# Gated cross-attention followed by a routed low-rank feed-forward layer

A Trainium2 kernel in raw Bass, and a series of changes to it. Each change is traced through the code, then its result is given.

The kernel first normalises `x` and forms query and key units with a seven-product block scheme, which the sync engine stores to `qk_units` in DRAM. It then walks `G` = 16 groups of four steps: the tensor engine computes scores, attention and output tiles, the scalar and vector engines split operands into high and low parts, and GPSIMD adds bias and mask and forms remainders. `acc` starts from the normalised rows and receives the output tiles of groups 0 to 14 through `add_out`; those of group 15 come from `late_banks` in `x1`. The tanh gate scales the rows through `gated_rstd` and the `wo` weights, and `plus_x` adds the original rows from `x_again`, a buffer that is loaded twice, before the feed-forward part. Every hand-off between engines is a counted semaphore wait.

## The inputs

The reference program's inputs, by name, type and shape:

~~~text
x: float32 [8, 128, 512]
ctx_4096: float32 [8, 128, 512]
mask_BxSxS2_bk0: bool [8, 128, 128]
g_xattn: float32 [1]
g_ffn: float32 [1]
L0_xattn_position_bias: float32 [32, 128, 128]
L0_xattn_ln_weight: float32 [512]
L0_xattn_w_q: float32 [4096, 512]
L0_xattn_w_k: float32 [4096, 512]
L0_xattn_w_v: float32 [4096, 512]
L0_xattn_w_out: float32 [512, 4096]
L0_ffn_base_W: float32 [512, 512]
L0_ffn_base_b: float32 [512]
L0_ffn_router_W: float32 [15, 512]
L0_ffn_router_b: float32 [15]
L0_ffn_A: float32 [8, 16, 512]
L0_ffn_B: float32 [8, 512, 16]
L0_ffn_expert_map: int32 [15]
~~~

## The kernel

This version passes the check below. Parts that the changes do not touch are left out, as marked.

~~~python
from contextlib import ExitStack
import concourse.bass as bass
from concourse import mybir
F32 = mybir.dt.float32
F32R = mybir.dt.float32r
U8 = mybir.dt.uint8
I32 = mybir.dt.int32
ALU = mybir.AluOpType
ACT = mybir.ActivationFunctionType
AX = mybir.AxisListType
P = 128
B, S, D = 8, 128, 512
H, DH = 32, 128
DC = D // P
HALVES = 2
BH = B // HALVES
TH = BH * S
G = H // 2
UNITS = 4 * G
JOBS = 2 * G
PLAIN = 2
NR, E, R = 15, 8, 16
ER = E * R
RW = ER + 16
LN_EPS = 1e-5
RMS_EPS = 1e-5
LORA_SCALE = 2.0
MASKED = 2.0 ** 100
B11, B21, B12, B22 = 0, 1, 2, 3
X_KEPT = {B11: 0, B21: 1, B22: 2}
T1, T2, T3, T4 = 0, 1, 2, 3
A11, A12, S1, S2, S3, S4, A22, A21 = range(8)
def build(nc, x, ctxT, mask, g_xattn, g_ffn, bias, lnw, wqk, wv, wo, baseT, base_b, loraR, router_b,
          lora_B, expert_map, qk_units, out):
    with ExitStack() as ctx:
        def psum(name, shape):
            return ctx.enter_context(nc.psum_tensor(name, shape, F32))
        def sem(name):
            return ctx.enter_context(nc.semaphore(name))
        def sb(name, shape, dt=F32):
            return ctx.enter_context(nc.sbuf_tensor(name, shape, dt))
        c_hi, c_lo = sb("c_hi", [P, 4, 2, TH], F32R), sb("c_lo", [P, 4, 2, TH], F32R)
        acc = sb("acc", [P, B, D])
        bias_sb = sb("bias_sb", [P, 2, S])
        maskneg = sb("maskneg", [P, B, S])
        mask8 = sb("mask8", [P, B, S], U8)
        row_bc = sb("row_bc", [P, D])
        ident = sb("ident", [P, P])
        valid = sb("valid", [P, B])
        negmean, norm_scale = sb("negmean", [P, 2, BH]), sb("norm_scale", [P, 2, BH])
        negmax, rowsum = sb("negmax", [P, BH]), sb("rowsum", [P, BH])
        rinv, rscale = sb("rinv", [P, BH]), sb("rscale", [P, BH])
        gate = sb("gate", [P, 2])
        tgate = sb("tgate", [P, 2])
        half_neg = sb("half_neg", [P, BH])
        bn6 = sb("bn6", [P, 2, BH, 6])
        mv = sb("mv", [P, 2, BH, 2])
        rstd_in, rstd = sb("rstd_in", [P, 2, BH]), sb("rstd", [P, 2, BH])
        rms_in, rms_r = sb("rms_in", [P, 2, BH]), sb("rms_r", [P, 2, BH])
        rb_bc = sb("rb_bc", [P, NR])
        emap = sb("emap", [P, NR], I32)
        emap_f = sb("emap_f", [P, NR])
# ... lines 63 to 72 left out
        with ExitStack() as first_phase:
            def sb_a(name, shape, dt=F32):
                return first_phase.enter_context(nc.sbuf_tensor(name, shape, dt))
# ... lines 76 to 93 left out
        v_hi0, v_lo0 = sb("v_hi0", [P, DC, 2 * DH], F32R), sb("v_lo0", [P, DC, 2 * DH], F32R)
        o_raw = sb("o_raw", [P, 2, D])
        qk = sb("qk", [P, 2, 2, 2 * TH], F32R)
        o_hi, o_lo = sb("o_hi", [P, 2, 2, D], F32R), sb("o_lo", [P, 2, 2, D], F32R)
        v_hi1, v_lo1 = sb("v_hi1", [P, DC, 2 * DH], F32R), sb("v_lo1", [P, DC, 2 * DH], F32R)
        bm, bms = sb("bm", [P, BH, S]), sb("bms", [P, BH, S])
        small_s, s_sb = sb("small_s", [P, BH, S]), sb("s_sb", [P, BH, S])
        p_exp, p_norm = sb("p_exp", [P, BH, S]), sb("p_norm", [P, BH, S])
        y_ring = sb("y_ring", [P, 2, D])
        spare = sb("spare", [P, D])
        base_raw = sb("base_raw", [P, DC, D])
        x_again = sb("x_again", [P, BH, D])
        w_loraB_hi, w_loraB_lo = sb("w_loraB_hi", [P, D], F32R), sb("w_loraB_lo", [P, D], F32R)
        gated_rstd = sb("gated_rstd", [P, 2, BH])
        v_hi, v_lo = [v_hi0, v_hi1], [v_lo0, v_lo1]
        picked = spare[:, 0:BH * E * NR].rearrange("p (i e n) -> p i e n", i=BH, e=E)
        Sb = psum("Sb", [P, BH, 2, S])
        Ab = psum("Ab", [P, BH, 2, S])
        Kb = psum("Kb", [P, D])
        Vb = psum("Vb", [P, 2, 2 * DH])
        QP = psum("QP", [P, TH])
        Ob = psum("Ob", [P, D])
        ld_w0 = [sem("ld_w0a"), sem("ld_w0b")]
        ld_w = [sem("ld_w0"), sem("ld_w1")]
        ld_c = [[sem(f"ld_c{k}_{c}") for c in range(2)] for k in range(4)]
        ld_x = [sem("ld_xA"), sem("ld_xB")]
# ... lines 120 to 123 left out
        ld_base, ld_lora, ld_loraB = sem("ld_base"), sem("ld_lora"), sem("ld_loraB")
        ld_x2 = [sem("ld_x2A"), sem("ld_x2B")]
        st = [sem(f"st{i}") for i in range(4)]
        stored = [sem("stored0"), sem("stored1")]
# ... lines 128 to 135 left out
        m_done = {i: sem(f"m{i}_done") for i in range(1, 8)}
        u1_done, u2_done, u3_done = sem("u1_done"), sem("u2_done"), sem("u3_done")
        c11_done, c12_done, c22_done = sem("c11_done"), sem("c12_done"), sem("c22_done")
        unit_hi_done = [sem(f"unit_hi_done{i}") for i in range(4)]
        unit_lo_done = [sem(f"unit_lo_done{i}") for i in range(4)]
        bn_done, stats_done, ms_done = sem("bn_done"), sem("stats_done"), sem("ms_done")
        rstd_done, rms_done = sem("rstd_done"), sem("rms_done")
        mean_done, scale_done, centred_done = sem("mean_done"), sem("scale_done"), sem("centred_done")
        hidden_done, xn_done, xt_psum, xev_done = (sem(n) for n in ("hidden_done", "xn_done", "xt_psum", "xev_done"))
        x_hi_done, x_lo_done = sem("x_hi_done"), sem("x_lo_done")
        tanh_done, mask_done, valid_done = sem("tanh_done"), sem("mask_done"), sem("valid_done")
        wv_hi_done, wv_lo_done = sem("wv_hi_done"), sem("wv_lo_done")
        wo_gated, gated_done = sem("wo_gated"), sem("gated_done")
        wo_hi_done, wo_lo_done = sem("wo_hi_done"), sem("wo_lo_done")
        scores_done, pt_done, pv_done = sem("scores_done"), sem("pt_done"), sem("pv_done")
        p_hi_done, a_hi_done, p_lo_done, a_lo_done = (sem(n) for n in (
            "p_hi_done", "a_hi_done", "p_lo_done", "a_lo_done"))
        small_s_done, small_a_done, exp_done = sem("small_s_done"), sem("small_a_done"), sem("exp_done")
        bm_done, bms_done, a_rest_done = sem("bm_done"), sem("bms_done"), sem("a_rest_done")
        s_done, max_done, rinv_done, rscale_done, norm_done = (sem(n) for n in (
            "s_done", "max_done", "rinv_done", "rscale_done", "norm_done"))
        v_done, v_hi_done, v_lo_done = sem("v_done"), sem("v_hi_done"), sem("v_lo_done")
        o_done, acc_done = sem("o_done"), sem("acc_done")
        f_w_hi, f_w_lo = sem("f_w_hi"), sem("f_w_lo")
        f_u, f_x1, f_bn, f_mv = sem("f_u"), sem("f_x1"), sem("f_bn"), sem("f_mv")
        f_stat, f_rstd, f_y = sem("f_stat"), sem("f_rstd"), sem("f_y")
        f_yt, f_yhi, f_ylo = sem("f_yt"), sem("f_yhi"), sem("f_ylo")
# ... lines 163 to 166 left out
        def reached(eng, s, n):
            if not isinstance(n, int) or n > 0:
                eng.wait_ge(s, n)
        def f32(ap):
            return ap.bitcast(F32)
        def tok(j):
            return slice(j * S, (j + 1) * S)
        def flat(t):
            names = "abcd"[:len(t.shape) - 1]
            return t.ap().rearrange(f"p {' '.join(names)} -> p ({' '.join(names)})")
        X = [flat(Sb)[:, 0:D], flat(Sb)[:, D:2 * D]]
        Y = flat(Ab)[:, 0:D]
        Z = [flat(Ab)[:, D:2 * D], Kb[:, :]]
# ... lines 180 to 183 left out
        def w_loaded(n):
            return w_raw[:, n % 2, :, :].rearrange("p (a b) n -> p a (b n)", b=2)[:, 0::3, :]
        R11, R21, R12, R22 = range(4)
        plain_bank = [[X[0], Z[0], Ob[:, :], QP[:, :]], [X[1], Y, Z[1], flat(Vb)]]
        def J(n):
            return n + 1 - PLAIN
        def x_columns(t, j):
            b = tok(j % BH)
            return t[:, 0:2, :, b].rearrange("p k c n -> p (k c) n") if j < BH else t[:, 2, :, b]
        def x_columns_psum(j):
            chunks = xT_bank.rearrange("p (c n) -> p c n", c=DC)
            return chunks if j < BH else chunks[:, 2:4, :]
# ... lines 196 to 199 left out
        def by_batch(ap):
            return ap.rearrange("p (b k) -> p b k", b=BH)
        def c_tile(t, j, c):
            return t[:, 2 * (j // BH) + c // 2, c % 2, tok(j % BH)]
        def c_columns(t, j):
            half = t[:, 2 * (j // BH):2 * (j // BH) + 2, :, tok(j % BH)]
            return half.rearrange("p k c n -> p (k c) n")
        xn_at = [xn[:, i, :] for i in range(4)]
        yT_bank = [QP[:, :], Kb[:, :]]
        RL = [flat(Vb)[:, 0:2 * RW].rearrange("p (i n) -> p i n", i=2),
# ... lines 210 to 212 left out
        FIRST_LATE = 2 * UNITS - B
# ... lines 214 to 217 left out
        LORA_V = 0
        @block.sync
        def _(sp):
# ... lines 221 to 227 left out
            def store(i, n):
                sp.wait_ge(unit_lo_done[i], n + 1)
                sp.dma_start(qk_units[4 * (n % G) + i, :, n // G, :], f32(unit_out[:, i, :])).then_inc(st[i], 16)
            def load_wv(g):
                reached(sp, wv_lo_done, g)
                sp.dma_start(v_raw[:, :, :], wv[g, :, :, :]).then_inc(ld_wv, 16)
            def load_wo(g):
                reached(sp, wo_lo_done, g)
                sp.dma_start(o_raw[:, :, :], wo[g, :, :, :]).then_inc(ld_o, 16)
            def load_bias(g, p):
                reached(sp, bm_done, 4 * g + p - 1)
                sp.dma_start(bias_sb[:, p, :], bias[2 * g + p, :, :]).then_inc(ld_bias[p], 16)
# ... lines 240 to 246 left out
            for h in range(HALVES):
                sp.dma_start(acc[:, BH * h:BH * h + BH, :], x[:, BH * h:BH * h + BH, :]).then_inc(ld_x[h], 16)
            sp.dma_start(mask8[:, :, :], mask).then_inc(ld_mask, 16)
            sp.dma_start(row_bc[:, :], lnw.broadcast_to([P, D])).then_inc(ld_lnw, 16)
# ... lines 251 to 287 left out
            def load_unit(t, parity):
                sp.wait_ge(scores_done, t - 1)
                sp.dma_start(f32(qk[:, parity, :, :]), qk_units[t, :, :, :]).then_inc(ld_qk[parity], 16)
            def group(g):
                first, last = (isinstance(g, int) and g == n for n in (0, G - 1))
                for s in range(4):
                    if first and s == 2:
                        for i in range(4):
                            sp.wait_ge(st[i], 16 * JOBS)
                    if not (last and s >= 2):
                        load_unit(4 * g + s + 2, s % 2)
                    if s == 2 and not (isinstance(g, int) and g >= G - 2):
                        load_wv(g + 2)
                    if s == 2 and isinstance(g, int) and g == G - 2:
                        sp.wait_ge(wv_lo_done, G)
                        sp.dma_start(v_raw[:, :, 0:RW], loraR).then_inc(ld_lora, 16)
                    if s == 2 and not last:
                        load_bias(g + 1, 0)
                    if s == 3 and not last:
                        load_wo(g + 1)
                        load_bias(g + 1, 1)
                    if s == 3 and last:
                        sp.wait_ge(wo_lo_done, G)
                        sp.dma_start(o_raw[:, 0, :], lora_B).then_inc(ld_loraB, 16)
                    if isinstance(g, int) and g == G - 2 and s == 0:
                        sp.wait_ge(f_u, BH)
                        sp.dma_start(x_again[:, :, :], x[:, BH:B, :]).then_inc(ld_x2[1], 16)
                    if first and s == 3:
                        sp.dma_start(base_raw[:, :, :], baseT).then_inc(ld_base, 16)
                        sp.dma_start(x_again[:, :, :], x[:, 0:BH, :]).then_inc(ld_x2[0], 16)
            for g in range(2):
                group(g)
            with sp.Fori(2, G - 2) as g:
                group(g)
            for g in range(G - 2, G):
                group(g)
            for j in range(B):
                sp.wait_ge(f_out, j + 1)
                sp.dma_start(out[:, j, :], out_ring[j % 2]).then_inc(stored[j % 2], 16)
            for done in stored:
                sp.wait_ge(done, 16 * (B // 2))
        @block.gpsimd
        def _(pool):
            pool.memset(ident[:, :], 0.0).then_inc(ident_zero, 1)
            pool.memset(half_neg[:, :], -0.5).then_inc(consts_done, 1)
            pool.iota(eidx[:, :], pattern=[[1, E]], base=0, channel_multiplier=0).then_inc(consts_done, 1)
            pool.wait_ge(ident_zero, 1)
            pool.affine_select(out=ident[:, :], in_=ident[:, :], compare_op=ALU.not_equal, fill=1.0,
                               base=0, pattern=[[-1, P]], channel_multiplier=1).then_inc(ident_done, 1)
# ... lines 337 to 345 left out
            def layernorm_root(h):
                pool.wait_ge(stats_done, 3 * h + 1)
                pool.tensor_tensor(rstd[:, h, :], rstd_in[:, h, :], half_neg[:, :], ALU.pow).then_inc(rstd_done, 1)
            def rms_root(h):
                pool.wait_ge(stats_done, 3 * h + 3)
                pool.tensor_tensor(rms_r[:, h, :], rms_in[:, h, :], half_neg[:, :], ALU.pow).then_inc(rms_done, 1)
            def x_sum_lo(k):
                pool.wait_ge(t_hi_done[k], 2)
                pool.tensor_tensor(t_lo[:, k, :, :], stage[:, xt_at[k], :, :], f32(t_hi[:, k, :, :]),
                                   ALU.subtract).then_inc(t_lo_done[k], 1)
# ... lines 356 to 363 left out
            def bias_and_mask(g, s):
# ... lines 365 to 372 left out
                pool.tensor_tensor(bm[:, :, :], maskneg[:, half * BH:(half + 1) * BH, :],
                                   one.broadcast_to([P, BH, S]), ALU.add).then_inc(bm_done, 1)
            def a_remainder(u, half, p):
                reached(pool, a_lo_done, u)
# ... lines 377 to 380 left out
            def late_low(n, dst, src, hi):
                pool.wait_ge(f_w_hi, n + 1)
                pool.tensor_tensor(dst, src, f32(hi), ALU.subtract).then_inc(f_w_lo, 1)
            def step(g, s, q):
                t = 4 * g + s
                first, last = (isinstance(g, int) and g == n for n in (0, G - 1))
                reached(pool, s_done, t)
                pool.wait_ge(small_s_done, t + 1)
                pool.wait_ge(bm_done, t + 1)
                pool.tensor_tensor(bms[:, :, :], bm[:, :, :], small_s[:, :, :], ALU.add).then_inc(bms_done, 1)
                if not (first and t < 2):
                    a_remainder(t - 2, ((s - 2) % 4) // 2, s % 2)
                if not (last and s == 3):
                    bias_and_mask(g + (s == 3), (s + 1) % 4)
                if s == 1 and not last:
                    split_wv_lo(g + 1, 1 - q)
                if s == 2:
                    split_wo_lo(g, q)
                if last and s < 2:
                    late_low(s, w_base_lo[:, 2 * s:2 * s + 2, :], base_raw[:, 2 * s:2 * s + 2, :],
                             w_base_hi[:, 2 * s:2 * s + 2, :])
                if last and s == 3:
                    late_low(2, v_lo[LORA_V][:, :, 0:RW], v_raw[:, :, 0:RW], v_hi[LORA_V][:, :, 0:RW])
# ... lines 404 to 430 left out
            def late_root(r):
                h, pair = r // 2, slice(2 * (r % 2), 2 * (r % 2) + 2)
                pool.wait_ge(f_stat, r + 1)
                pool.tensor_tensor(rstd[:, h, pair], rstd_in[:, h, pair], half_neg[:, 0:2], ALU.pow).then_inc(f_rstd, 1)
            a_remainder(UNITS - 2, 1, 0)
            late_root(0)
# ... lines 437 to 440 left out
            for j in range(B):
                if j == 2:
                    late_root(2)
                    late_root(3)
                pool.wait_ge(f_x1, j + 1)
                reached(pool, f_out, j - 1)
                if j < 2:
                    pool.wait_ge(exp_done, UNITS)
                    pool.wait_ge(bms_done, UNITS)
                pool.tensor_tensor(x1b[j % 2], acc[:, j, :], row_bc[:, :], ALU.add).then_inc(f_x1b, 1)
        @block.scalar
        def _(act):
            def high(dst, src, done):
                act.activation(dst, src, ACT.Copy).then_inc(done, 1)
            def context_hi(k, c):
                act.wait_ge(ld_c[k][c], 16)
                high(c_hi[:, k, c, :], stage[:, k, c, :], c_hi_done[k])
# ... lines 458 to 511 left out
                act.wait_ge(c22_done, J(n))
                unit_hi(R22, n, C22)
            def c21_hi(n):
                act.wait_ge(m_done[4], J(n))
                unit_hi(R21, n, X[n % 2])
            def centred(j):
                h, i = j // BH, j % BH
                act.wait_ge(mean_done, h + 1)
                act.activation(acc[:, j, :], acc[:, j, :], ACT.Identity,
                               bias=negmean[:, h, i:i + 1]).then_inc(centred_done, 1)
            def hidden(j):
                h, i = j // BH, j % BH
                act.wait_ge(gated_done, 1)
                act.wait_ge(xn_done, j + 1)
                act.activation(acc[:, j, :], acc[:, j, :], ACT.Identity,
                               scale=gated_rstd[:, h, i:i + 1]).then_inc(hidden_done, 1)
            def x_evict(j):
                act.wait_ge(xt_psum, j + 1)
                if j == 0:
                    for k in range(4):
                        act.wait_ge(c_lo_done[k], 2)
                    act.wait_ge(t_lo_done[T4], 1)
                act.activation(c_columns(stage, j), xT_bank.rearrange("p (c n) -> p c n", c=DC),
                               ACT.Copy).then_inc(xev_done, 1)
                high(x_columns(x_hi, j), x_columns_psum(j), x_hi_done)
            def x_sum_hi(k, m):
                act.wait_ge(xt_done, {T1: 1, T3: 2, T2: 3, T4: 4}[k])
                act.wait_ge(m_done[m], J(G - 1))
                high(t_hi[:, k, :, :], stage[:, xt_at[k], :, :], t_hi_done[k])
            def split_wv_hi(g, q):
                act.wait_ge(ld_wv, 16 * (g + 1))
                reached(act, v_done, 4 * g - 4)
                high(v_hi[q][:, :, :], v_raw[:, :, :], wv_hi_done)
            def split_wo_hi(g, q):
                act.wait_ge(ld_o, 16 * (g + 1))
                act.wait_ge(tanh_done, 1)
                act.activation(o_raw[:, :, :], o_raw[:, :, :], ACT.Identity,
                               scale=tgate[:, 0:1]).then_inc(wo_gated, 1)
                act.wait_ge(wo_gated, g + 1)
                reached(act, o_done, 8 * g - 8)
                high(o_hi[:, q, :, :], o_raw[:, :, :], wo_hi_done)
            def small_scores(u):
                act.wait_ge(scores_done, u + 1)
                reached(act, bms_done, u)
                if isinstance(u, int) and u == 0:
                    act.wait_ge(c12_done, J(JOBS - 1))
                act.activation(small_s[:, :, :], Sb[:, :, 1, :], ACT.Copy).then_inc(small_s_done, 1)
            def attention_hi(u, half, p):
                act.wait_ge(pv_done, u + 1)
                high(by_batch(A_hi[:, half, p, :]), Ab[:, :, 0, :], a_hi_done)
            def small_attention(u):
# ... lines 563 to 580 left out
            def late_high(dst, src):
                high(dst, src, f_w_hi)
            def step(g, s, q):
                t = 4 * g + s
                first, last = (isinstance(g, int) and g == n for n in (0, G - 1))
                if not (first and t < 2):
                    attention_hi(t - 2, ((s - 2) % 4) // 2, s % 2)
                small_scores(t)
                if not (first and t < 2):
                    small_attention(t - 2)
                if not (first and t < 1):
                    probs_hi(t - 1)
                exponentials(t)
                if not (last and s == 3):
                    v_piece_hi(t + 1, (s + 1) % 4)
                if s == 0 and not last:
                    split_wv_hi(g + 1, 1 - q)
                if s == 1:
                    split_wo_hi(g, q)
                if last and s == 0:
                    act.wait_ge(ld_base, 16)
                if last and s < 2:
                    late_high(w_base_hi[:, 2 * s:2 * s + 2, :], base_raw[:, 2 * s:2 * s + 2, :])
                if last and s == 2:
                    act.wait_ge(ld_lora, 16)
                    late_high(v_hi[LORA_V][:, :, 0:RW], v_raw[:, :, 0:RW])
# ... lines 607 to 630 left out
            for n in range(PLAIN, JOBS + 1):
# ... lines 632 to 666 left out
                if n == 3:
                    act.wait_ge(ld_gate, 32)
                    act.activation(tgate[:, :], gate[:, :], ACT.Tanh).then_inc(tanh_done, 1)
                if n == 23:
                    split_wv_hi(0, 0)
# ... lines 672 to 684 left out
            def y_hi(j):
                act.wait_ge(f_yt, j + 1)
                if j == 0:
                    act.wait_ge(v_done, UNITS)
                high(c_columns(c_hi, j), yT_bank[j % 2].rearrange("p (c n) -> p c n", c=DC), f_yhi)
            def route_exp(h):
# ... lines 691 to 714 left out
        def _(dve):
            def low(dst, src, hi, done):
                dve.tensor_tensor(dst, src, f32(hi), ALU.subtract).then_inc(done, 1)
# ... lines 718 to 738 left out
            def weight_sums(n):
                w = w_raw[:, n % 2, :, :]
                dve.wait_ge(ld_w[n % 2], 16 * ((n + 1) // 2))
                dve.tensor_tensor(w[:, S1, :], w[:, A21, :], w[:, A22, :], ALU.add).then_inc(s_add, 1)
                dve.tensor_tensor(w[:, S3, :], w[:, A11, :], w[:, A21, :], ALU.subtract).then_inc(s_add, 1)
                dve.wait_ge(s_add, 4 * J(n) - 3)
# ... lines 745 to 750 left out
            def c11(n):
# ... lines 752 to 754 left out
                if n == PLAIN:
                    dve.wait_ge(unit_lo_done[R22], n)
                dve.tensor_tensor(C11, Y, U1[:, :], ALU.add).then_inc(c11_done, 1)
            def c22(n):
                dve.wait_ge(m_done[5], J(n))
                dve.wait_ge(u3_done, J(n))
                dve.wait_ge(unit_lo_done[R12], n)
                dve.tensor_tensor(C22, Z[n % 2], U3[:, :], ALU.add).then_inc(c22_done, 1)
            def c12(n):
                dve.wait_ge(m_done[3], J(n))
                dve.wait_ge(u2_done, J(n))
                dve.wait_ge(unit_lo_done[R22], n + 1)
                dve.tensor_tensor(C12, Z[n % 2], U2[:, n % 2, :], ALU.add).then_inc(c12_done, 1)
            def unit_lo(i, n, src):
                dve.wait_ge(unit_hi_done[i], n + 1)
                low(unit_half(i, n, 1), by_batch(src), unit_half(i, n, 0), unit_lo_done[i])
            def layernorm_stats(h):
                dve.wait_ge(ld_x[h], 16)
                for i in range(BH):
                    dve.bn_stats(bn6[:, h, i, :], acc[:, BH * h + i, :]).then_inc(bn_done, 1)
                for i in range(BH):
                    dve.wait_ge(bn_done, 2 * BH * h + i + 1)
                    dve.bn_aggr(mv[:, h, i, :], bn6[:, h, i, :]).then_inc(bn_done, 1)
                dve.wait_ge(bn_done, 2 * BH * (h + 1))
                dve.tensor_scalar(rstd_in[:, h, :], mv[:, h, :, 1], LN_EPS, None, ALU.add).then_inc(stats_done, 1)
                dve.tensor_scalar(negmean[:, h, :], mv[:, h, :, 0], -1.0, None, ALU.mult).then_inc(mean_done, 1)
            def norm_scales(h):
                dve.wait_ge(rms_done, h + 1)
                dve.tensor_tensor(norm_scale[:, h, :], rstd[:, h, :], rms_r[:, h, :], ALU.mult).then_inc(scale_done, 1)
            def rms_stats(h):
                dve.wait_ge(rstd_done, h + 1)
                dve.tensor_tensor(rms_in[:, h, :], mv[:, h, :, 1], rstd[:, h, :], ALU.mult).then_inc(ms_done, 1)
                dve.wait_ge(ms_done, h + 1)
                dve.tensor_tensor(rms_in[:, h, :], rms_in[:, h, :], rstd[:, h, :], ALU.mult).then_inc(stats_done, 1)
                dve.wait_ge(stats_done, 3 * h + 2)
                dve.tensor_scalar(rms_in[:, h, :], rms_in[:, h, :], RMS_EPS, None, ALU.add).then_inc(stats_done, 1)
            def normed(j):
                h, i = j // BH, j % BH
# ... lines 793 to 798 left out
                reached(dve, xt_psum, j - 3)
                dve.scalar_tensor_tensor(out=xn_at[j % BH], in0=acc[:, j, :], scalar=norm_scale[:, h, i:i + 1],
                                         in1=row_bc[:, :], op0=ALU.mult, op1=ALU.mult).then_inc(xn_done, 1)
            def x_tile_lo(j):
                dve.wait_ge(x_hi_done, j + 1)
                low(x_columns(x_lo, j), x_columns_psum(j), x_columns(x_hi, j), x_lo_done)
            def x_sum(k, a, b, before):
                dve.wait_ge(xev_done, B)
                reached(dve, xt_done, before)
                dve.tensor_tensor(stage[:, xt_at[k], :, :], stage[:, a, :, :], stage[:, b, :, :],
                                  ALU.subtract).then_inc(xt_done, 1)
            def x_sum_lo(k):
                dve.wait_ge(t_hi_done[k], 2)
                low(t_lo[:, k, :, :], stage[:, xt_at[k], :, :], t_hi[:, k, :, :], t_lo_done[k])
            def gated_scales():
                dve.wait_ge(tanh_done, 1)
                dve.wait_ge(rstd_done, 2)
                dve.tensor_scalar(gated_rstd[:, :, :], rstd[:, :, :], tgate[:, 0:1], None,
                                  ALU.mult).then_inc(gated_done, 1)
            def mask_valid():
                dve.wait_ge(ld_mask, 16)
                dve.tensor_reduce(valid[:, :], mask8[:, :, :], AX.X, ALU.max).then_inc(valid_done, 1)
            def mask_negative():
                dve.tensor_scalar(maskneg[:, :, :], mask8[:, :, :], 1.0, MASKED, ALU.subtract,
                                  ALU.mult).then_inc(mask_done, 1)
            chained = [0]
            def tick(ins):
                chained[0] += 1
                ins.then_inc(f_chain, 1)
                dve.wait_ge(f_chain, chained[0])
            def gated_base_b():
                dve.wait_ge(ld_bb, 16)
                dve.wait_ge(tanh_done, 1)
                dve.tensor_scalar(row_bc[:, :], row_bc[:, :], tgate[:, 1:2], None, ALU.mult).then_inc(f_tb, 1)
            def router_constants():
                dve.wait_ge(ld_small, 32)
# ... lines 835 to 841 left out
            def scores(u):
                reached(dve, exp_done, u)
                dve.wait_ge(bms_done, u + 1)
                dve.tensor_tensor(s_sb[:, :, :], Sb[:, :, 0, :], bms[:, :, :], ALU.add).then_inc(s_done, 1)
                dve.wait_ge(s_done, u + 1)
                dve.tensor_reduce(negmax[:, :], s_sb[:, :, :], AX.X, ALU.max, negate=True).then_inc(max_done, 1)
            def attention_lo(u, half, p):
                dve.wait_ge(a_rest_done, u + 1)
                dve.tensor_tensor(by_batch(A_lo[:, half, p, :]), Ab[:, :, 0, :], by_batch(a_rest[:, :]),
                                  ALU.add).then_inc(a_lo_done, 1)
            def normalise(u, half):
                dve.wait_ge(exp_done, u + 1)
                dve.reciprocal(rinv[:, :], rowsum[:, :]).then_inc(rinv_done, 1)
                dve.wait_ge(rinv_done, u + 1)
                dve.tensor_tensor(rscale[:, :], rinv[:, :], valid[:, half * BH:(half + 1) * BH],
                                  ALU.mult).then_inc(rscale_done, 1)
                dve.wait_ge(rscale_done, u + 1)
                reached(dve, pt_done, u)
                scale = rscale[:, :].rearrange("p (b o) -> p b o", o=1).broadcast_to([P, BH, S])
                dve.tensor_tensor(p_norm[:, :, :], p_exp[:, :, :], scale, ALU.mult).then_inc(norm_done, 1)
            def probs_lo(u):
                dve.wait_ge(p_hi_done, u + 1)
                low(P_hl[:, :, 1, :], by_batch(QP[:, :]), P_hl[:, :, 0, :], p_lo_done)
# ... lines 865 to 867 left out
            def add_out(n, j, bank):
                dve.wait_ge(o_done, n + 1)
                dve.tensor_tensor(acc[:, j, :], bank[:, :], acc[:, j, :], ALU.add).then_inc(acc_done, 1)
            def step(g, s, q):
                t = 4 * g + s
                first, last = (isinstance(g, int) and g == n for n in (0, G - 1))
                if isinstance(g, int) and g == 0 and s == 3:
                    dve.wait_ge(hidden_done, B)
                if not first:
                    add_out(2 * t - 8, (2 * s) % B, Ob)
                scores(t)
                if not (first and t < 2):
                    attention_lo(t - 2, ((s - 2) % 4) // 2, s % 2)
                if not (first and t < 1):
                    probs_lo(t - 1)
                if not first:
                    add_out(2 * t - 7, (2 * s + 1) % B, Kb)
                if not (last and s == 3):
                    v_piece_lo(t + 1, (s + 1) % 4)
                normalise(t, s // 2)
# ... lines 888 to 917 left out
            for n in range(PLAIN, JOBS + 1):
# ... lines 919 to 947 left out
                    norm_scales(0)
                    rms_stats(1)
                if n == 6:
                    norm_scales(1)
                if 5 <= n < 5 + B:
                    normed(n - 5)
                if n == 14:
                    x_sum(T1, B12, B11, 0)
                    x_sum(T3, B22, B12, 1)
                if n == 15:
                    x_sum(T2, B22, B11, 2)
                    x_sum(T4, B21, B22, 3)
                if n == 16:
                    gated_scales()
                if n == 17:
                    mask_valid()
                    mask_negative()
                if n == 18:
                    gated_base_b()
                    router_constants()
                if n > PLAIN:
                    c12(n - 1)
                    unit_lo(R12, n - 1, C12)
            def plus_x(j, added):
                dve.wait_ge(ld_x2[j // BH], 16)
                dve.wait_ge(acc_done, added)
                dve.tensor_tensor(acc[:, j, :], acc[:, j, :], x_again[:, j % BH, :], ALU.add).then_inc(f_u, 1)
            for s in range(4):
                step(0, s, 0)
            for s in range(4):
                step(1, s, 1)
                plus_x(s, s + 1)
            dve.wait_ge(f_u, BH)
            with dve.Fori(2, G - 2, 2) as g:
                for q in range(2):
                    for s in range(4):
                        step(g + q, s, q)
            for s in range(4):
                dve.wait_ge(f_u, BH + s)
                step(G - 2, s, 0)
                plus_x(BH + s, B * (G - 2) if s == 3 else B * (G - 4) + BH + s + 1)
            dve.wait_ge(f_u, B)
            for s in range(4):
                step(G - 1, s, 1)
            def x1(j):
                dve.wait_ge(o_done, FIRST_LATE + j + 1)
                dve.wait_ge(acc_done, FIRST_LATE - B + j + 1)
                dve.tensor_tensor(acc[:, j, :], late_banks[j], acc[:, j, :], ALU.add).then_inc(f_x1, 1)
            def x1_spread(j):
                dve.wait_ge(f_x1, j + 1)
                dve.bn_stats(bn6[:, j // BH, j % BH, :], acc[:, j, :]).then_inc(f_bn, 1)
            def x1_stats(j):
                dve.wait_ge(f_bn, j + 1)
                dve.bn_aggr(mv[:, j // BH, j % BH, :], bn6[:, j // BH, j % BH, :]).then_inc(f_mv, 1)
            def x1_tile(j):
                x1(j)
                x1_spread(j)
            def x1_pair_stats(r):
                x1_stats(2 * r)
                x1_stats(2 * r + 1)
                dve.wait_ge(f_mv, 2 * r + 2)
                h, pair = r // 2, slice(2 * (r % 2), 2 * (r % 2) + 2)
                dve.tensor_scalar(rstd_in[:, h, pair], mv[:, h, pair, 1], LN_EPS, None, ALU.add).then_inc(f_stat, 1)
            def y(j):
                h, i = j // BH, j % BH
                if i % 2 == 0:
                    dve.wait_ge(f_rstd, j // 2 + 1)
                reached(dve, f_yt, j - 1)
                dve.tensor_scalar(y_ring[:, j % 2, :], acc[:, j, :], mv[:, h, i, 0:1], rstd[:, h, i:i + 1],
                                  ALU.subtract, ALU.mult).then_inc(f_y, 1)
            def y_lo(j):
                dve.wait_ge(f_yhi, j + 1)
                low(c_columns(c_lo, j), yT_bank[j % 2].rearrange("p (c n) -> p c n", c=DC),
                    c_columns(c_hi, j), f_ylo)
            def logits(h):
                for k in range(2):
                    dve.wait_ge(f_rl, 2 * h + k + 1)
                    bc = rb_bc[:, :].rearrange("p (a n) -> p a n", a=1).broadcast_to([P, 2, NR])
                    tick(dve.tensor_tensor(lg[:, 2 * k:2 * k + 2, :], RL[k][:, :, ER:ER + NR], bc, ALU.add))
                tick(dve.tensor_reduce(lmax[:, :], lg[:, :, :], AX.X, ALU.max))
                top = lmax[:, :].rearrange("p (b o) -> p b o", o=1).broadcast_to([P, BH, NR])
                dve.tensor_tensor(lg[:, :, :], lg[:, :, :], top, ALU.subtract).then_inc(f_lg, 1)
            def route(h):
                dve.wait_ge(f_exp, h + 1)
                tick(dve.tensor_reduce(lsum[:, :], le[:, :, :], AX.X, ALU.add))
                tick(dve.reciprocal(lrec[:, :], lsum[:, :]))
                inv = lrec[:, :].rearrange("p (b o) -> p b o", o=1).broadcast_to([P, BH, NR])
                tick(dve.tensor_tensor(probs[:, :, :], le[:, :, :], inv, ALU.mult))
                for i in range(BH):
                    ins = dve.max(top8[:, i, :], probs[:, i, :])
                tick(ins)
                for i in range(BH):
                    ins = dve.match_replace(rest[:, i, :], top8[:, i, :], probs[:, i, :], 0.0)
                tick(ins)
                tick(dve.tensor_tensor(chosen[:, :, :], probs[:, :, :], rest[:, :, :], ALU.subtract))
                sel = chosen[:, :, :].rearrange("p i (a n) -> p i a n", a=1).broadcast_to([P, BH, E, NR])
                one = onehot[:, :, :].rearrange("p (a e) n -> p a e n", a=1).broadcast_to([P, BH, E, NR])
                tick(dve.tensor_tensor(picked, sel, one, ALU.mult))
                tick(dve.tensor_reduce(we[:, :, :], picked, AX.X, ALU.add))
                reached(dve, f_hwt, h)
                dve.wait_ge(pt_done, UNITS)
                for i in range(BH):
                    w = we[:, i, :].rearrange("p (e o) -> p e o", o=1).broadcast_to([P, E, R])
                    ins = dve.tensor_tensor(hw[:, i, :].rearrange("p (e r) -> p e r", e=E),
                                            RL[i // 2][:, i % 2, 0:ER].rearrange("p (e r) -> p e r", e=E), w, ALU.mult)
                ins.then_inc(f_hw, 1)
# ... lines 1054 to 1056 left out
            def result(j):
                dve.wait_ge(f_base, j + 1)
                dve.wait_ge(f_x1b, j + 1)
                reached(dve, stored[j % 2], 16 * (j // 2))
                dve.scalar_tensor_tensor(out=out_ring[j % 2], in0=base_bank[j % BH], scalar=tgate[:, 1:2],
                                         in1=x1b[j % 2], op0=ALU.mult, op1=ALU.add).then_inc(f_out, 1)
            x1_tile(0)
            x1_tile(1)
            x1_pair_stats(0)
            attention_lo(UNITS - 2, 1, 0)
            x1_tile(2)
            y(0)
            y(1)
            x1_tile(3)
            x1_pair_stats(1)
            y_lo(0)
            y_lo(1)
            y(2)
            y(3)
            y_lo(2)
            y_lo(3)
            probs_lo(UNITS - 1)
            logits(0)
            route(0)
            attention_lo(UNITS - 1, 1, 1)
            hw_lo(0)
            x1_tile(4)
            x1_tile(5)
            x1_pair_stats(2)
            x1_tile(6)
            y(4)
            y(5)
            x1_tile(7)
            x1_pair_stats(3)
# ... lines 1091 to 1106 left out
        def _(pe):
# ... lines 1108 to 1225 left out
            def late_out(j):
                out_tile(FIRST_LATE + j, G - 1, j, 1, late_banks[j])
# ... lines 1228 to 1258 left out
            def y_transpose(j):
                pe.wait_ge(f_y, j + 1)
                reached(pe, f_ylo, j - 1)
                if j == 0:
                    pe.wait_ge(p_lo_done, UNITS - 1)
                if j == 1:
                    pe.wait_ge(acc_done, FIRST_LATE)
                if j == BH:
                    pe.wait_ge(f_x1, B)
                for c in range(DC):
                    last = pe.transpose(yT_bank[j % 2][:, c * P:(c + 1) * P], y_ring[:, j % 2, c * P:(c + 1) * P],
                                        ident[:, :])
                last.then_inc(f_yt, 1)
            def step(g, s, q):
                t = 4 * g + s
                first, last = (isinstance(g, int) and g == n for n in (0, G - 1))
                scores(t, g, s)
                if last and s == 3:
                    out_tile(FIRST_LATE - 1, g - 1, 7, 1 - q, Kb[:, :])
                    transpose_probs(t - 1)
                    late_out(0)
                    pe.wait_ge(v_lo_done, UNITS)
                    late_out(1)
                    apply_probs(t - 1, 1, 0, 4 * g + 4)
                    late_out(2)
                    late_out(3)
                    y_transpose(0)
                    y_transpose(1)
                    return
                v, gv, i, qv = t + 1, g + (s == 3), (s + 1) % 4, 1 - q if s == 3 else q
                v_tile(v, gv, i, 0, qv)
                if not first:
                    out_tile(2 * t - 7, g - 1, 2 * s + 1, 1 - q, Kb[:, :])
                if not (first and t < 1):
                    transpose_probs(t - 1)
                v_tile(v, gv, i, 1, qv)
                if s == 3:
                    out_tile(2 * t - 6, g, 0, q, Ob[:, :])
                elif not first:
                    out_tile(2 * t - 6, g - 1, 2 * s + 2, 1 - q, Ob[:, :])
                if not (first and t < 1):
                    u_half, u_p = ((s - 1) % 4) // 2, (s - 1) % 2
                    u_g4 = 4 * (g if s > 0 else g - 1)
                    apply_probs(t - 1, u_half, u_p, u_g4 + 2 * u_half + 2)
# ... lines 1303 to 1331 left out
            def lora_and_router(h, k):
                pe.wait_ge(f_w_lo, 3)
                reached(pe, f_hw, h)
                if h == 0:
                    pe.wait_ge(f_x1, BH)
                for i in (2 * k, 2 * k + 1):
                    j = BH * h + i
# ... lines 1339 to 1344 left out
            def base(j):
                i = j % BH
                pe.wait_ge(f_w_lo, 2)
                if j == 0:
                    pe.wait_ge(s_done, UNITS)
                    pe.wait_ge(small_s_done, UNITS)
                if j == 2:
                    pe.wait_ge(a_lo_done, UNITS)
                reached(pe, f_out, j - BH + 1)
                for c in range(DC):
# ... lines 1355 to 1377 left out
            hw_transpose(0)
            pe.wait_ge(p_lo_done, UNITS)
            late_out(4)
            pe.wait_ge(f_hwlo, 1)
# ... lines 1382 to 1404 left out
_INPUTS = ["x", "ctxT", "mask", "g_xattn", "g_ffn", "bias", "lnw", "wqk", "wv", "wo", "baseT", "base_b",
           "loraR", "router_b", "lora_B", "expert_map"]
def kernel(x, ctx_4096, mask_BxSxS2_bk0, g_xattn, g_ffn, L0_xattn_position_bias, L0_xattn_ln_weight,
# ... lines 1408 to 1412 left out
    def by_chunk(w):
        return np.asarray(w).reshape(-1, DC, P).transpose(2, 1, 0)
    def heads(w, n):
        return np.asarray(w).reshape(H // n, n * DH, DC, P).transpose(0, 3, 2, 1)
    def head_pairs(w):
        a = heads(w, 1).reshape(G, 2, P, 2, 2 * DH)
        return np.stack([a[:, 0, :, 0], a[:, 0, :, 1], a[:, 1, :, 1], a[:, 1, :, 0]], axis=2)
    def token_blocks(c):
        return by_chunk(c).reshape(P, 2, 2, HALVES, TH).transpose(0, 3, 1, 2, 4).reshape(P, 4, 2, TH)
# ... lines 1422 to 1442 left out
    args = [nc.dram_tensor(n, given[n].shape, mybir.dt.from_np(given[n].dtype), kind="ExternalInput").ap()
            for n in _INPUTS]
    args.append(nc.dram_tensor("qk_units", (UNITS, P, 2, 2 * TH), F32, kind="Internal").ap())
    args.append(nc.dram_tensor("out", (P, B, D), F32, kind="ExternalOutput").ap())
# ... lines 1447 to 1450 left out
~~~

## The check

Each version is built for the chip and then run in the instruction-level simulator with its race detector on. The run must end, and the outputs must be finite and agree with the reference within bounds. A version can fail by a data race (a PSUM bank conflict among them), a semaphore race, a deadlock, NaN or inf, wrong values, a read of memory that it has not written, or a refusal by the build. The simulator fills memory that was never written with NaN and refuses most reads of bytes that still belong to an earlier tile.

## Change 1, to the kernel above

~~~diff
--- before.py
+++ after.py
@@ -104,7 +104,6 @@
         base_raw = sb("base_raw", [P, DC, D])
         x_again = sb("x_again", [P, BH, D])
         w_loraB_hi, w_loraB_lo = sb("w_loraB_hi", [P, D], F32R), sb("w_loraB_lo", [P, D], F32R)
-        gated_rstd = sb("gated_rstd", [P, 2, BH])
         v_hi, v_lo = [v_hi0, v_hi1], [v_lo0, v_lo1]
         picked = spare[:, 0:BH * E * NR].rearrange("p (i e n) -> p i e n", i=BH, e=E)
         Sb = psum("Sb", [P, BH, 2, S])
@@ -145,7 +144,6 @@
         x_hi_done, x_lo_done = sem("x_hi_done"), sem("x_lo_done")
         tanh_done, mask_done, valid_done = sem("tanh_done"), sem("mask_done"), sem("valid_done")
         wv_hi_done, wv_lo_done = sem("wv_hi_done"), sem("wv_lo_done")
-        wo_gated, gated_done = sem("wo_gated"), sem("gated_done")
         wo_hi_done, wo_lo_done = sem("wo_hi_done"), sem("wo_lo_done")
         scores_done, pt_done, pv_done = sem("scores_done"), sem("pt_done"), sem("pv_done")
         p_hi_done, a_hi_done, p_lo_done, a_lo_done = (sem(n) for n in (
@@ -309,9 +307,6 @@
                     if s == 3 and last:
                         sp.wait_ge(wo_lo_done, G)
                         sp.dma_start(o_raw[:, 0, :], lora_B).then_inc(ld_loraB, 16)
-                    if isinstance(g, int) and g == G - 2 and s == 0:
-                        sp.wait_ge(f_u, BH)
-                        sp.dma_start(x_again[:, :, :], x[:, BH:B, :]).then_inc(ld_x2[1], 16)
                     if first and s == 3:
                         sp.dma_start(base_raw[:, :, :], baseT).then_inc(ld_base, 16)
                         sp.dma_start(x_again[:, :, :], x[:, 0:BH, :]).then_inc(ld_x2[0], 16)
@@ -321,6 +316,8 @@
                 group(g)
             for g in range(G - 2, G):
                 group(g)
+            sp.wait_ge(f_u, BH)
+            sp.dma_start(x_again[:, :, :], x[:, BH:B, :]).then_inc(ld_x2[1], 16)
             for j in range(B):
                 sp.wait_ge(f_out, j + 1)
                 sp.dma_start(out[:, j, :], out_ring[j % 2]).then_inc(stored[j % 2], 16)
@@ -521,10 +518,10 @@
                                bias=negmean[:, h, i:i + 1]).then_inc(centred_done, 1)
             def hidden(j):
                 h, i = j // BH, j % BH
-                act.wait_ge(gated_done, 1)
+                act.wait_ge(rstd_done, h + 1)
                 act.wait_ge(xn_done, j + 1)
                 act.activation(acc[:, j, :], acc[:, j, :], ACT.Identity,
-                               scale=gated_rstd[:, h, i:i + 1]).then_inc(hidden_done, 1)
+                               scale=rstd[:, h, i:i + 1]).then_inc(hidden_done, 1)
             def x_evict(j):
                 act.wait_ge(xt_psum, j + 1)
                 if j == 0:
@@ -544,10 +541,6 @@
                 high(v_hi[q][:, :, :], v_raw[:, :, :], wv_hi_done)
             def split_wo_hi(g, q):
                 act.wait_ge(ld_o, 16 * (g + 1))
-                act.wait_ge(tanh_done, 1)
-                act.activation(o_raw[:, :, :], o_raw[:, :, :], ACT.Identity,
-                               scale=tgate[:, 0:1]).then_inc(wo_gated, 1)
-                act.wait_ge(wo_gated, g + 1)
                 reached(act, o_done, 8 * g - 8)
                 high(o_hi[:, q, :, :], o_raw[:, :, :], wo_hi_done)
             def small_scores(u):
@@ -810,11 +803,6 @@
             def x_sum_lo(k):
                 dve.wait_ge(t_hi_done[k], 2)
                 low(t_lo[:, k, :, :], stage[:, xt_at[k], :, :], t_hi[:, k, :, :], t_lo_done[k])
-            def gated_scales():
-                dve.wait_ge(tanh_done, 1)
-                dve.wait_ge(rstd_done, 2)
-                dve.tensor_scalar(gated_rstd[:, :, :], rstd[:, :, :], tgate[:, 0:1], None,
-                                  ALU.mult).then_inc(gated_done, 1)
             def mask_valid():
                 dve.wait_ge(ld_mask, 16)
                 dve.tensor_reduce(valid[:, :], mask8[:, :, :], AX.X, ALU.max).then_inc(valid_done, 1)
@@ -957,8 +945,6 @@
                 if n == 15:
                     x_sum(T2, B22, B11, 2)
                     x_sum(T4, B21, B22, 3)
-                if n == 16:
-                    gated_scales()
                 if n == 17:
                     mask_valid()
                     mask_negative()
@@ -968,31 +954,32 @@
                 if n > PLAIN:
                     c12(n - 1)
                     unit_lo(R12, n - 1, C12)
-            def plus_x(j, added):
-                dve.wait_ge(ld_x2[j // BH], 16)
-                dve.wait_ge(acc_done, added)
-                dve.tensor_tensor(acc[:, j, :], acc[:, j, :], x_again[:, j % BH, :], ALU.add).then_inc(f_u, 1)
-            for s in range(4):
-                step(0, s, 0)
-            for s in range(4):
-                step(1, s, 1)
-                plus_x(s, s + 1)
-            dve.wait_ge(f_u, BH)
+            for g in range(2):
+                for s in range(4):
+                    step(g, s, g)
             with dve.Fori(2, G - 2, 2) as g:
                 for q in range(2):
                     for s in range(4):
                         step(g + q, s, q)
             for s in range(4):
-                dve.wait_ge(f_u, BH + s)
                 step(G - 2, s, 0)
-                plus_x(BH + s, B * (G - 2) if s == 3 else B * (G - 4) + BH + s + 1)
-            dve.wait_ge(f_u, B)
+            def x_plus_gated(j):
+                dve.wait_ge(acc_done, 2 * UNITS - 2 * B + j + 1)
+                if j % BH == 0:
+                    dve.wait_ge(ld_x2[j // BH], 16)
+                    dve.wait_ge(tanh_done, 1)
+                dve.scalar_tensor_tensor(out=acc[:, j, :], in0=acc[:, j, :], scalar=tgate[:, 0:1],
+                                         in1=x_again[:, j % BH, :], op0=ALU.mult, op1=ALU.add).then_inc(f_u, 1)
             for s in range(4):
                 step(G - 1, s, 1)
+                if s == 1:
+                    for j in range(BH):
+                        x_plus_gated(j)
             def x1(j):
                 dve.wait_ge(o_done, FIRST_LATE + j + 1)
-                dve.wait_ge(acc_done, FIRST_LATE - B + j + 1)
-                dve.tensor_tensor(acc[:, j, :], late_banks[j], acc[:, j, :], ALU.add).then_inc(f_x1, 1)
+                dve.wait_ge(f_u, j + 1)
+                dve.scalar_tensor_tensor(out=acc[:, j, :], in0=late_banks[j], scalar=tgate[:, 0:1],
+                                         in1=acc[:, j, :], op0=ALU.mult, op1=ALU.add).then_inc(f_x1, 1)
             def x1_spread(j):
                 dve.wait_ge(f_x1, j + 1)
                 dve.bn_stats(bn6[:, j // BH, j % BH, :], acc[:, j, :]).then_inc(f_bn, 1)
@@ -1075,6 +1062,8 @@
             y(3)
             y_lo(2)
             y_lo(3)
+            for j in range(BH, B):
+                x_plus_gated(j)
             probs_lo(UNITS - 1)
             logits(0)
             route(0)
~~~

The change stops scaling the hidden rows and `wo` by the tanh gate, applies `tgate` in `x_plus_gated` and `x1` instead, and moves the second `x_again` load after the last group. Two things are to be checked: whether `x_again` holds the matching half of `x` at every `x_plus_gated` read, and whether every term summed into `acc`, except `x`, is scaled by `tgate` exactly once.

Both loads of `x_again` are issued by SP. The first stands in group 0 and raises `ld_x2[0]`; the second follows `sp.wait_ge(f_u, BH)`. Only `x_plus_gated` raises `f_u`, and its first four calls, behind `step(G - 1, 1, 1)`, read the first half, so count 4 means that four reads have completed. Those calls wait for `acc_done`, `ld_x2[0]` and `tanh_done`, none of which SP supplies after its `f_u` wait, so no circle forms. The calls for tiles 4 to 7 follow a wait for `ld_x2[1]`. Every read meets its own half.

Hidden rows are now scaled by `rstd` alone, and `split_wo_hi` copies `o_raw` unscaled. Group 15 takes `acc_done` from 112 to 120 and adds tile j at count 113 + j, the value `2 * UNITS - 2 * B + j + 1`. The hidden row and the outputs of groups 0 to 14 are therefore complete when `x_plus_gated` multiplies them by `tgate` and adds `x`. `x1` waits for `f_u` at j + 1, multiplies only `late_banks[j]`, and adds `acc` unscaled. Each term is gated once, and `x` never.

Verdict: it passes the check.

Result: the version passed the check.

## Change 2, to the kernel above

~~~diff
--- before.py
+++ after.py
@@ -47,6 +47,7 @@
         row_bc = sb("row_bc", [P, D])
         ident = sb("ident", [P, P])
         valid = sb("valid", [P, B])
+        gated_rstd = sb("gated_rstd", [P, 2, BH])
         negmean, norm_scale = sb("negmean", [P, 2, BH]), sb("norm_scale", [P, 2, BH])
         negmax, rowsum = sb("negmax", [P, BH]), sb("rowsum", [P, BH])
         rinv, rscale = sb("rinv", [P, BH]), sb("rscale", [P, BH])
@@ -104,7 +105,6 @@
         base_raw = sb("base_raw", [P, DC, D])
         x_again = sb("x_again", [P, BH, D])
         w_loraB_hi, w_loraB_lo = sb("w_loraB_hi", [P, D], F32R), sb("w_loraB_lo", [P, D], F32R)
-        gated_rstd = sb("gated_rstd", [P, 2, BH])
         v_hi, v_lo = [v_hi0, v_hi1], [v_lo0, v_lo1]
         picked = spare[:, 0:BH * E * NR].rearrange("p (i e n) -> p i e n", i=BH, e=E)
         Sb = psum("Sb", [P, BH, 2, S])
@@ -983,16 +983,24 @@
                     for s in range(4):
                         step(g + q, s, q)
             for s in range(4):
-                dve.wait_ge(f_u, BH + s)
                 step(G - 2, s, 0)
-                plus_x(BH + s, B * (G - 2) if s == 3 else B * (G - 4) + BH + s + 1)
-            dve.wait_ge(f_u, B)
+            def x_plus_gated(j):
+                dve.wait_ge(acc_done, 2 * UNITS - 2 * B + j + 1)
+                if j % BH == 0:
+                    dve.wait_ge(ld_x2[j // BH], 16)
+                    dve.wait_ge(tanh_done, 1)
+                dve.scalar_tensor_tensor(out=acc[:, j, :], in0=acc[:, j, :], scalar=tgate[:, 0:1],
+                                         in1=x_again[:, j % BH, :], op0=ALU.mult, op1=ALU.add).then_inc(f_u, 1)
             for s in range(4):
                 step(G - 1, s, 1)
+                if s == 1:
+                    for j in range(BH):
+                        x_plus_gated(j)
             def x1(j):
                 dve.wait_ge(o_done, FIRST_LATE + j + 1)
-                dve.wait_ge(acc_done, FIRST_LATE - B + j + 1)
-                dve.tensor_tensor(acc[:, j, :], late_banks[j], acc[:, j, :], ALU.add).then_inc(f_x1, 1)
+                dve.wait_ge(f_u, j + 1)
+                dve.scalar_tensor_tensor(out=acc[:, j, :], in0=late_banks[j], scalar=tgate[:, 0:1],
+                                         in1=acc[:, j, :], op0=ALU.mult, op1=ALU.add).then_inc(f_x1, 1)
             def x1_spread(j):
                 dve.wait_ge(f_x1, j + 1)
                 dve.bn_stats(bn6[:, j // BH, j % BH, :], acc[:, j, :]).then_inc(f_bn, 1)
@@ -1075,6 +1083,8 @@
             y(3)
             y_lo(2)
             y_lo(3)
+            for j in range(BH, B):
+                x_plus_gated(j)
             probs_lo(UNITS - 1)
             logits(0)
             route(0)
~~~

The change allocates `gated_rstd` earlier, replaces the `plus_x` calls of group `G - 2` with `x_plus_gated` on all eight tiles, and makes `x1` scale `late_banks` by `tgate`. Two things are to be checked: whether each tile of `acc` receives `x` once and every other term gated once, and whether `f_u` holds the second `x_again` load until `x_plus_gated` has read the first half.

`hidden` still uses `scale=gated_rstd[:, h, i:i + 1]`, and `split_wo_hi` still multiplies `o_raw` by `tgate[:, 0:1]`, so the rows, the `add_out` terms and `late_banks` all arrive gated. `plus_x(s, s + 1)` still adds `x` to tiles 0 to 3 in group 1. `x_plus_gated` then multiplies `acc` by `tgate` again, and `x1` does the same to `late_banks`. Tiles 4 to 7 get `x` once but carry the gate squared on every other term. Tiles 0 to 3 also keep `tgate` times the `x` from `plus_x`, beneath a second addition from `x_again`.

The four `plus_x` calls bring `f_u` to 4 in group 1, so SP's wait in group 14 passes and the second half is loaded. SP issues that load ahead of `load_unit(61)`. Both span 128 partitions, hence 16 engines, and the Trainium skill's DMA page has each engine's increment land after its earlier writes. `x_plus_gated(0)` to `(3)` run behind `step(G - 1, 1, 1)`, which needs the scores of unit 61, and of the two `x_again` loads they wait only for `ld_x2[0]`. Tile j receives row j + 4 of `x`: finite, wrong values.

Verdict: it gives wrong values.

Result: the version gave wrong values.

~~~text
output 0 (8, 128, 512): relative error 4.343e-01 (under 2e-2 is asked for); farthest at (3, 111, 495): -16.056598663330078 for -24.837207794189453
~~~

## Change 3, on top of change 1

~~~diff
--- before.py
+++ after.py
@@ -954,9 +954,16 @@
                 if n > PLAIN:
                     c12(n - 1)
                     unit_lo(R12, n - 1, C12)
-            for g in range(2):
-                for s in range(4):
-                    step(g, s, g)
+            def plus_x(j, added):
+                dve.wait_ge(ld_x2[j // BH], 16)
+                dve.wait_ge(acc_done, added)
+                dve.tensor_tensor(acc[:, j, :], acc[:, j, :], x_again[:, j % BH, :], ALU.add).then_inc(f_u, 1)
+            for s in range(4):
+                step(0, s, 0)
+            for s in range(4):
+                step(1, s, 1)
+                plus_x(s, s + 1)
+            dve.wait_ge(f_u, BH)
             with dve.Fori(2, G - 2, 2) as g:
                 for q in range(2):
                     for s in range(4):
~~~

The change defines `plus_x` and calls it after each step of group 1 on tiles 0 to 3, followed by a wait for `f_u` to reach `BH`. Two things are to be checked: whether `f_u` reaches `BH` only after the last read of the first half in `x_again`, and whether each tile of `acc` receives `x` exactly once and unscaled by `tgate`.

Two functions now raise `f_u`. `plus_x(0)` to `plus_x(3)` take it from 0 to 4 in group 1. `x_plus_gated(0)` to `(3)` read the same four tiles of `x_again` after `step(G - 1, 1, 1)` and take it from 4 to 8. SP's `sp.wait_ge(f_u, BH)` asks for 4, a count that has stood since group 1.

The last of SP's other waits ahead of that load are `scores_done` at 62 in `load_unit(63)` and `wo_lo_done` at 16. GPSIMD reaches `split_wo_lo` for group 15 in its step 62, whose printed waits on the vector engine ask for `s_done` 62 and `a_lo_done` 60. Both are raised inside `step(G - 1, 1, 1)`, ahead of the `x_plus_gated` calls. None of these counts covers those reads, so the load of `x[:, BH:B, :]` over `x_again` races with them.

Tiles 0 to 3 also become `tgate` times a sum that already holds `x`, plus `x` again; tiles 4 to 7 get it once. That fault needs finished outputs to show, and the unordered write comes before them.

Verdict: it fails with a data race.

Result: the version failed with a data race.

~~~text
RaceCondition: Single-core race (core 0)
WRITE(x_again) without proper synchronization with prior op READ(x_again) which is DVE instruction #1041, but this WRITE is only synchronized with DVE instructions through #1033. The current op is SDMA packets on HWDGE queue of SP (qSPDynamicHW) engines 0,1,2,3,4,5,6,7,8,9,10,11,12,13,14,15 (#310 on engine 0).
Prior Instruction I-4185 : DVE TensorScalarPtr wait:S[acc_done]>=115 out=[dt.float32@acc_set+1024:[[4096, 128], [1, 512]]] in=[dt.float32@acc_set+1024:[[4096, 128], [1, 512]], dt.float32@tgate_set:[[2, 128], [1, 1]], dt.float32@x_again_set+1024:[[2048, 128], [1, 512]]] op0=AluOpType.mult reverse0=False op1=AluOpType.add reverse1=False apply_transpose=False is_tensor_scalar_addr=False is_scalar_tensor_tensor=True is_tensor_tensor_scan=False negate_second_output=False  update:S[f_u]++1
[cut]
~~~
